# A change to a kernel

A Trainium2 kernel in raw Bass. Each change is traced through the code before it is run; then its result is given, and at the end why.

## The inputs

The reference program's inputs, by name, type and shape:

~~~text
x: float32 [8, 256, 256]
ctx_512: float32 [8, 120, 128]
L0_xattn_Wq: float32 [256, 256]
L0_xattn_bq: float32 [256]
L0_xattn_Wk: float32 [128, 256]
L0_xattn_bk: float32 [256]
L0_xattn_Wv: float32 [128, 256]
L0_xattn_bv: float32 [256]
L0_xattn_Wo: float32 [256, 256]
L0_xattn_bo: float32 [256]
L0_ffn_w_gate: float32 [1024, 256]
L0_ffn_w_up: float32 [1024, 256]
L0_ffn_w_down: float32 [256, 1024]
L1_xattn_ln1_g: float32 [256]
L1_xattn_ln1_b: float32 [256]
L1_xattn_ln2_g: float32 [256]
L1_xattn_ln2_b: float32 [256]
L1_xattn_a1_wq: float32 [16, 256, 32]
L1_xattn_a1_wk: float32 [16, 256, 32]
L1_xattn_a1_wv: float32 [16, 256, 32]
L1_xattn_a1_li1_w: float32 [512, 256]
L1_xattn_a1_li1_b: float32 [256]
L1_xattn_a1_lnx_g: float32 [256]
L1_xattn_a1_lnx_b: float32 [256]
L1_xattn_a1_lny_g: float32 [256]
L1_xattn_a1_lny_b: float32 [256]
L1_xattn_a1_ln3_g: float32 [256]
L1_xattn_a1_ln3_b: float32 [256]
L1_xattn_a1_li2_w: float32 [256, 1024]
L1_xattn_a1_li2_b: float32 [1024]
L1_xattn_a1_li3_w: float32 [1024, 256]
L1_xattn_a1_li3_b: float32 [256]
L1_xattn_a2_wq: float32 [16, 256, 32]
L1_xattn_a2_wk: float32 [16, 128, 32]
L1_xattn_a2_wv: float32 [16, 128, 32]
L1_xattn_a2_li1_w: float32 [512, 256]
L1_xattn_a2_li1_b: float32 [256]
L1_xattn_a2_lnx_g: float32 [256]
L1_xattn_a2_lnx_b: float32 [256]
L1_xattn_a2_lny_g: float32 [128]
L1_xattn_a2_lny_b: float32 [128]
L1_xattn_a2_ln3_g: float32 [256]
L1_xattn_a2_ln3_b: float32 [256]
L1_xattn_a2_li2_w: float32 [256, 1024]
L1_xattn_a2_li2_b: float32 [1024]
L1_xattn_a2_li3_w: float32 [1024, 256]
L1_xattn_a2_li3_b: float32 [256]
L1_ffn_W1: float32 [8, 256, 1024]
L1_ffn_W2: float32 [8, 1024, 256]
L1_ffn_Wg: float32 [256, 8]
L1_ffn_bg: float32 [8]
~~~

## The kernel

This version passes the check below. Parts that the changes do not touch are left out, as marked.

~~~python
from contextlib import ExitStack
import concourse.bass as bass
from concourse import mybir
F32 = mybir.dt.float32
BF16 = mybir.dt.bfloat16
F32R = mybir.dt.float32r
I32 = mybir.dt.int32
ALU = mybir.AluOpType
ACT = mybir.ActivationFunctionType
AX = mybir.AxisListType
P = 128
B, S, D = 8, 256, 256
# ... lines 13 to 18 left out
T = S // P
KC = D // P
HC = INNER // P
TILES = B * T
TOKENS = B * S
NP = B // 2
PT_TILES = 2 * T
PS = 2 * S
# ... lines 27 to 35 left out
L0_UNITS, A1_UNITS, A2_UNITS = 2 * B, 4 * B, 2 * B
TOTAL_AT, ROUND_AT = 4, (6, 9, 12)
FIRST = {"L0": 0, "a1": L0_UNITS, "a2": L0_UNITS + A1_UNITS}
COUNT = {"L0": L0_UNITS, "a1": A1_UNITS, "a2": A2_UNITS}
def build(nc, ins, out):
    ctx = ExitStack()
    with ctx:
# ... lines 43 to 68 left out
        maxT = layer("maxT", [P, S], F32R)
# ... lines 70 to 77 left out
        for a in ("a1", "a2"):
            PP += [f"L1_xattn_{a}_{n}" for n in ("lnx_g", "lnx_b", "lny_g", "lny_b", "ln3_g", "ln3_b", "li2_b")]
# ... lines 80 to 115 left out
        QT0 = [view(r_v, 2048 * p, [KC, PS]) for p in range(NP)]
# ... lines 117 to 133 left out
        PT_FIRST = view(r_a, 0, [4, 2 * S])
        PT_SECOND = {"L0": view(r_a, 6400, [4, 2 * S]), "a1": view(r_w, 3072, [4, 2 * S]), "a2": view(r_k, 0, [4, 2 * S])}
        PT_LATER = view(r_k, 0, [4, 2 * S])
        PM = view(r_a, 2048, [4, 2, P])
        MX = max_rows[:]
        OS = [view(r_a, 3328 + 1024 * k, [2, 2 * S]) for k in range(2)]
        TS = view(r_a, 5376, [2 * S])
        TL = [view(r_a, 3328 + (2 * S + 32) * k, [2 * S + 32]) for k in range(2)]
        TN = [view(r_a, 3328 + 2 * (2 * S + 32) + S * k, [S]) for k in range(2)]
        RT = [view(r_a, at, [2 * S]) for at in (5888, 2048)]
# ... lines 144 to 152 left out
        QT = [view(r_q, 2048 * p, [4, PS]) for p in range(NP)]
# ... lines 154 to 196 left out
        def out_width(n):
            return 2 * S if UNIT_OF[n][0] == "a2" else S
        def both_bank(x):
            return row_bank(2)[:, S * x:S * (x + 1)]
        def values_bank(n, x):
            at = S * x if UNIT_OF[n][0] == "a2" else 0
            return row_bank(2)[:, at:at + S]
        def sums_bank(n, x):
            at = S * x if UNIT_OF[n][0] == "a2" else 0
            return row_bank(3)[:, at:at + S]
# ... lines 207 to 225 left out
        class Route:
            def __init__(self, first, blocks, tiles, small_area, hit_area, wide_area):
                self.first, self.blocks, self.tiles = first, blocks, tiles
                self.eight = [small_area.take(E) for _ in range(8)]
                self.pos, self.lane_of, self.first_of = (small_area.take(tiles) for _ in range(3))
                self.block_e = small_area.take(blocks)
                self.hit = hit_area.take(tiles * blocks).rearrange("p (t b) -> p t b", t=tiles)
                self.own_ids, self.tile_ids = (hit_area.take(tiles * blocks // 2).bitcast(BF16).rearrange("p (t b) -> p t b", t=tiles)
                                               for _ in range(2))
                self.below = hit_area.take(blocks * E).rearrange("p (u e) -> p u e", e=E)
                self.place, self.out_of = (wide_area.take(tiles * E).rearrange("p (t e) -> p t e", e=E) for _ in range(2))
# ... lines 237 to 239 left out
        ps = ctx.enter_context(nc.psum_tensor("ps", [P, 8, 512], F32))
        area_w = Area(r_w, 0, 5120)
        ROUTES = [Route(0, EARLY, EARLY_TILES, area, Area(flat_max, 0, T * P), Area(r_a, 9472, 10432)),
                  Route(EARLY, LATER, TILES, area_w, area_w, area_w)]
        def first_weights(b):
            return (b + 2) % W1_BUFS
        NAMES = ["x_loaded0", "x_loaded1", "x_loaded2", "x_loaded3", "x0_half", "xh0_half", "ctx_loaded", "w0_loaded", "pv_loaded", "bv0_loaded", "bv_loaded",
                 "q_loaded0", "q_loaded1", "q_loaded2", "wo_loaded", "moe_loaded", "a1_loaded", "li_a1_loaded", "a2_loaded",
                 "ctx2_loaded", "li_a2_loaded", "x5_stored", "x5h_stored",
                 "const_ready", "masks_ready", "sel_ready", "pvT_done", "pv_ready", "bkm_ready", "vm_zeroed",
                 "dve_chain", "pool_chain", "var_ready", "rstd_ready",
                 "ctxT_done", "ctxT_ready", "kv0_done", "km_ready", "vm_ready", "xh_ready", "xT_done", "ft_ready", "q0_done", "q0_ready",
                 "wsum_ready", "wtot_done", "wtot_used", "scale_ready", "scaled", "rounded", "tern_ready", "ternT_done", "ternT_ready",
                 "s_done", "half_max", "value_max", "max_ready", "maxT_done", "maxT_ready", "z_done0", "z_done1", "exp_done", "pm_ready", "sums_done", "pv_done", "sums_read", "rec_ready", "tn_ready", "os_ready", "rt_ready", "oT_ready",
                 "xbo_ready", "wo_done", "wo_used", "n1_ready", "n1T_done", "n1T_ready", "gu_done", "silu_done", "hh_done",
                 "hq_ready", "n2_ready", "n2T_done", "n2T_ready", "dn0_done", "x3_ready",
                 "c_xh_ready", "c_xT_done", "c_ftx_ready", "c_fty_ready", "c_done", "c_ready", "y_li1_ready",
                 "li1_done", "xb_ready", "yb_ready", "xh3_ready", "x3T_done", "ft3_ready", "xhq_ready", "xqT_done", "ftq_ready",
                 "r_done", "r_ready", "dn_done", "y_ready", "cxh_ready", "cyT_done", "cyT_ready", "d_lid_ready",
                 "x5_last_stored", "x5h_last_stored", "x5_half", "chosen", "x5_ready", "dn_half", "xh_half", "xT_half", "fq_half", "logits_done", "lg_ready", "x_pre_ready"]
        w2_loaded = ctx.enter_context(nc.semaphore("w2_loaded"))
        sem = {n: layer_sems.enter_context(nc.semaphore(n)) for n in NAMES}
        ENAMES = ["ids_ready", "counts_done", "route_chain", "slots_ready", "lanes_ready", "ids_done", "experts_known",
                  "xhatT_done", "feat_ready", "h_done", "gelu_done", "out_done", "z_ready"]
        es = {n: ctx.enter_context(nc.semaphore("e_" + n)) for n in ENAMES}
        w1_loaded = [ctx.enter_context(nc.semaphore(f"w1_loaded{k}")) for k in range(W1_BUFS)]
        rows_loaded = [ctx.enter_context(nc.semaphore(f"rows_loaded{k}")) for k in range(ROWS)]
        scattered = [ctx.enter_context(nc.semaphore(f"scattered{k}")) for k in range(2)]
        UNIT_OF, TOTAL = {}, L0_UNITS + A1_UNITS + A2_UNITS
        for a in ("L0", "a1", "a2"):
            per = COUNT[a] // B
            for i in range(COUNT[a]):
                UNIT_OF[FIRST[a] + i] = (a, i // per, i % per)
        def queries(n, j, x, t=None):
            a, b, m = UNIT_OF[n]
            q = (QT0 if a == "L0" else QT)[b // 2][32 * j:32 * j + 32]
            m = 2 * m + x if a == "a2" else m
            at = (b % 2) * S
            return q[:, m, at:at + S] if t is None else q[:, m, at + t * P:at + (t + 1) * P]
        def head_reciprocals(n):
            return sa(RS if n % 2 == 0 else LG, HEADS)
        def keys(n, j, x=None):
            a, b, m = UNIT_OF[n]
            if a == "L0":
                k = KM0[32 * j:32 * j + 32]
                return k[:, 2 * m:2 * m + 2, b, :] if x is None else k[:, 2 * m + x, b, :]
            if a == "a1":
                k = KT[b // 2][32 * j:32 * j + 32]
                at = (b % 2) * S
                return k[:, m, at:at + S] if x is None else k[:, m, at + (1 - x) * P:at + (2 - x) * P]
            return KT2[b // 2][32 * j:32 * j + 32, 2 * m + x, b % 2, :]
        def values(n, j, x):
            a, b, m = UNIT_OF[n]
            if a == "L0":
                return VM[0:KV, b, 4 * m + j, x, :]
            if a == "a1":
                return V1[b // 2][:, (b % 2) * T + 1 - x, (4 * m + j) * D1:(4 * m + j + 1) * D1]
            return V2[b][0:KV, (4 * (2 * m + x) + j) * D1:(4 * (2 * m + x) + j + 1) * D1]
        def attended_rows(n):
            a, b, m = UNIT_OF[n]
            q = slice((b % 2) * S, (b % 2 + 1) * S)
# ... lines 301 to 307 stand in the diff
                return PT_FIRST
            return PT_LATER if a == "a1" and n - FIRST["a1"] > MOVED_AT else PT_SECOND[a]
        def nkeys(n):
            return P if UNIT_OF[n][0] == "a1" else KV
        def column(n, x):
            return slice(S * x, S * (x + 1)) if n is None or UNIT_OF[n][0] == "a1" else slice(PS_KV * x, PS_KV * (x + 1))
        with nc.Block() as block:
            @block.sync
            def _(sp):
                def load(name, dst, src):
                    sp.dma_start(dst, src).then_inc(sem[name], 16)
                def chunked(n):
                    return ins[n].rearrange("(c p) n -> p c n", p=P)
                def heads(name, n, dst):
                    for c in range(ins[n].shape[1] // P):
                        load(name, dst[:, c, :].rearrange("p (h d) -> p h d", h=HEADS),
                             ins[n][:, c * P:(c + 1) * P, :].rearrange("h p d -> p h d"))
                def x_load(p):
                    load(f"x_loaded{p}", X[p], x_rows[PS * p:PS * (p + 1), :].rearrange("(t q) n -> q t n", q=P))
                for h, name in enumerate(("x0_half", "x_loaded0")):
                    load(name, X[0][:, 2 * h:2 * h + 2, :], x_rows[S * h:S * (h + 1), :].rearrange("(t q) n -> q t n", q=P))
                load("ctx_loaded", CT[0:KV], ins["ctx_512"].rearrange("b k n -> k b n"))
                load("w0_loaded", wk0, ins["L0_xattn_Wk"])
                load("w0_loaded", wv0, ins["L0_xattn_Wv"])
                load("w0_loaded", wq0, chunked("L0_xattn_Wq"))
                x_load(1)
                for n in PP:
                    c0, m = col[n]
                    load("pv_loaded", pv_rows[c0:c0 + m, :], ins[n].rearrange("(c p) -> c p", p=P))
                def rows(name, k):
                    load(name, bvec[:, k, :], ins[BC[k]].rearrange("(a n) -> a n", a=1).to_broadcast([P, D]))
                rows("bv0_loaded", 0)
                for p in range(2, NP):
                    x_load(p)
                load("q_loaded0", raw[0].rearrange("p (c i) -> p c i", i=D), chunked("L0_ffn_w_gate"))
                load("q_loaded1", raw[1].rearrange("p (c i) -> p c i", i=D), chunked("L0_ffn_w_up"))
                load("q_loaded2", raw[2].rearrange("p (c i) -> p c i", i=INNER), chunked("L0_ffn_w_down"))
                for k in range(1, len(BC)):
                    rows("bv_loaded", k)
                load("wo_loaded", wo0, chunked("L0_xattn_Wo"))
                load("moe_loaded", wg_moe[:], chunked("L1_ffn_Wg"))
                load("moe_loaded", bgt[:], ins["L1_ffn_bg"].rearrange("(a n) -> a n", a=1).to_broadcast([P, E]))
                for n in ("wq", "wk", "wv"):
                    heads("a1_loaded", f"L1_xattn_a1_{n}", W1[n])
                sp.wait_ge(sem["c_done"], 12 * NP)
                for n in ("li1", "li2"):
                    load("li_a1_loaded", LI["a1"][n], chunked(f"L1_xattn_a1_{n}_w"))
                load("ctx2_loaded", CT2[0:KV], ins["ctx_512"].rearrange("b k n -> k b n"))
                for n in ("wk", "wv", "wq"):
                    heads("a2_loaded", f"L1_xattn_a2_{n}", W2[n])
                sp.wait_ge(sem["pv_done"], FIRST["a1"] + MOVED_AT)
                load("li_a1_loaded", LI["a1"]["li3"], chunked("L1_xattn_a1_li3_w"))
                sp.wait_ge(sem["dn_done"], NP)
                for n in ("li1", "li2", "li3"):
                    load("li_a2_loaded", LI["a2"][n], chunked(f"L1_xattn_a2_{n}_w"))
                def second_weights(e):
                    sp.dma_start(W2A[:, e], ins["L1_ffn_W2"][e].rearrange("(c p) n -> p c n", p=P)).then_inc(w2_loaded, 16)
                sp.wait_ge(sem["pv_done"], TOTAL)
                for e in range(6):
                    second_weights(e)
                def rows_store(p, name, half):
# ... lines 369 to 401 left out
            def _(pool):
# ... lines 403 to 408 left out
                def rstd(tiles=PT_TILES, twice=False):
# ... lines 410 to 415 left out
                    if twice:
                        link(pool.tensor_tensor(ve, v, onepe[:, 0:tiles], ALU.mult))
# ... lines 418 to 449 left out
                                   pattern=[[16, 8]], channel_multiplier=-1)
                for x in range(2):
                    last = pool.affine_select(out=own_row[:, x, :], in_=own_row[:, x, :], compare_op=ALU.not_equal, fill=1.0,
                                              base=-2 * x - 1, pattern=[[-32, 4]], channel_multiplier=1)
                last.then_inc(sem["masks_ready"], 1)
                rstd(2)
                rstd(2)
                for p in range(1, NP):
                    rstd()
                pool.wait_ge(sem["bv_loaded"], 16 * (len(BC) - 1))
                def scaled(n, count):
                    pool.wait_ge(sem["rt_ready"], count)
                    pool.wait_ge(sem["os_ready"], n - L0_UNITS + 1)
                    dst, o, r = attended_rows(n)
                    pool.tensor_tensor(dst, o, r, ALU.mult).then_inc(sem["oT_ready"], 1)
                def past_maxima(a, i):
                    if i < COUNT[a]:
                        pool.wait_ge(sem["max_ready"], FIRST[a] + i + 1)
                def divided(n):
                    pool.wait_ge(sem["rec_ready"], n + 1)
                    if n >= 2:
                        pool.wait_ge(sem["oT_ready"], n - 1)
                    heads = TL[n % 2].rearrange("p (x c) -> p x c", x=2)[:, :, 0:S].rearrange("p x (k c) -> p k x c", c=32)[:, :, :, 0:16]
                    rec = head_reciprocals(n).rearrange("p (k x o) -> p k x o", x=2, o=1).to_broadcast([P, S // 32, 2, 16])
                    pool.tensor_tensor(TN[n % 2].rearrange("p (k x d) -> p k x d", x=2, d=16), heads, rec, ALU.mult
                                       ).then_inc(sem["tn_ready"], 1)
                for i in range(L0_UNITS):
                    if i == L0_UNITS - 1:
                        rstd()
                    divided(i)
                    if i in (2, 5, 8, 11):
                        p = (2, 5, 8, 11).index(i)
                        pool.wait_ge(sem["xh_ready"], p + 1)
                        past_maxima("L0", i + 3)
                        pool.tensor_tensor(X[p], X[p], bv("L0_xattn_bo"), ALU.add).then_inc(sem["xbo_ready"], 1)
                rstd()
                rstd()
                rstd(twice=True)
                rstd()
                rstd()
                rstd(twice=True)
                rstd()
                rstd(twice=True)
                rstd()
                rstd(twice=True)
                rstd()
                def causal(n, h):
                    pool.wait_ge(sem["exp_done"], 2 * n + (1 if h == 1 else 2))
                    for x in range(2):
                        q0 = S * x + (1 - x) * P
                        ins_ = pool.affine_select(out=PM[:, 2 * h:2 * h + 2, x, :], in_=weights_buf(n)[:, 2 * h:2 * h + 2, q0:q0 + P],
                                                  compare_op=ALU.is_gt, fill=0.0, base=0, pattern=[[0, 2], [-1, P]],
                                                  channel_multiplier=1)
                        ins_.then_inc(sem["pm_ready"], 1)
                def add_li1(t, a):
                    pool.tensor_tensor(y_all[:, t, :], y_all[:, t, :], bvec[:, BC.index(f"L1_xattn_{a}_li1_b"), :], ALU.add
                                       ).then_inc(sem["y_li1_ready"], 1)
                n0 = FIRST["a1"]
                for i in range(A1_UNITS):
                    if i >= 1:
# ... lines 510 to 515 stand in the diff
                        add_li1(i // 2, "a1")
                    if i == CTX_STATS[-1] + 1:
                        rstd(B)
                def y_plus(p):
                    pool.wait_ge(sem["xb_ready"], p + 1)
                    pool.wait_ge(sem["xh3_ready"], p + 1)
                    link(pool.tensor_tensor(Y[p], Y[p], XB["a1"][p % 2], ALU.add))
                    pool.tensor_tensor(Y[p], Y[p], bv("L1_xattn_a1_li3_b"), ALU.add).then_inc(sem["yb_ready"], 1)
                pool.wait_ge(sem["d_lid_ready"], 1)
# ... lines 525 to 530 stand in the diff
                        rstd()
# ... lines 532 to 538 stand in the diff
                    pool.wait_ge(sem["y_li1_ready"], TILES + t + 1)
                    link(pool.tensor_tensor(x_all[:, t, :], x_all[:, t, :], y_all[:, t, :], ALU.add))
                    pool.tensor_tensor(x_all[:, t, :], x_all[:, t, :], bvec[:, BC.index("L1_xattn_a2_li3_b"), :], ALU.add
                                       ).then_inc(sem["x_pre_ready"], 1)
                for i in range(NP + 1):
                    if i < NP:
                        if i >= 1:
                            rstd()
                        pool.wait_ge(sem["xb_ready"], NP + i + 1)
                        pool.wait_ge(sem["xh3_ready"], NP + i + 1)
                        pool.wait_ge(sem["x_pre_ready"], PT_TILES * (i + 1))
                        pool.tensor_tensor(X[i], X[i], XB["a2"][i % 2], ALU.add).then_inc(sem["yb_ready"], 1)
                    if 1 <= i < NP:
                        rstd()
                    if i == 1:
                        for o, pattern, base, step in ((number, [[P, LATER], [0, E]], 0, 0), (block_row, [[P, LATER]], 0, 0),
                                                       (lane_no, [[1, P]], 0, 0), (own_no, [[0, 1]], 0, 1),
                                                       (tile_row, [[P, TILES], [0, LATER]], -PAD_ID, 0)):
                            pool.iota(o, pattern=pattern, base=base, channel_multiplier=step,
                                      allow_small_or_imprecise_dtypes=True).then_inc(es["ids_ready"], 1)
                def gather(b):
                    n = EARLY_TILES * P if b < EARLY else TOKENS
                    pool.indirect_dma_start(RB[b % ROWS], None, x5_all[0:n, :], bass.IndirectOffsetOnAxis(ap=slot_ids[:, b:b + 1], axis=0),
                                            bounds_check=n - 1, oob_is_err=False).then_inc(rows_loaded[b % ROWS], 16)
                def scatter(b):
                    pool.wait_ge(es["z_ready"], b + 1)
                    pool.indirect_dma_start(out_rows, bass.IndirectOffsetOnAxis(ap=slot_ids[:, b:b + 1], axis=0),
                                            RB[b % ROWS][:, 0:D], None, bounds_check=TOKENS - 1, oob_is_err=False
                                            ).then_inc(scattered[b % 2], 16)
                pool.wait_ge(sem["x5_stored"], 16 * (NP - 1))
                pool.wait_ge(sem["x5h_stored"], 16 * (NP - 1))
                pool.wait_ge(es["slots_ready"], 1)
                gather(0)
                gather(1)
                rstd(2)
                for b in range(2, EARLY):
                    gather(b)
                rstd(2)
                for b in range(BLOCKS):
                    scatter(b)
                    if b == 1:
                        pool.wait_ge(es["slots_ready"], 2)
                        pool.wait_ge(sem["x5_last_stored"], 16)
                        pool.wait_ge(sem["x5h_last_stored"], 16)
                        for k in range(EARLY, ROWS):
                            gather(k)
                    if b >= 1 and b + ROWS - 1 < BLOCKS:
                        pool.wait_ge(scattered[(b - 1) % 2], 16 * ((b - 1) // 2 + 1))
                        gather(b + ROWS - 1)
                for k in range(2):
                    pool.wait_ge(scattered[k], 16 * ((BLOCKS + 1 - k) // 2))
            @block.vector
            def _(dve):
                chain = norms = 0
                def step(ins_):
                    nonlocal chain
                    ins_.then_inc(sem["dve_chain"], 1)
                    chain += 1
                    dve.wait_ge(sem["dve_chain"], chain)
                def stats(src, rows=P, tiles=PT_TILES):
                    nonlocal norms
# ... lines 600 to 603 left out
                    step(ins_)
# ... lines 605 to 612 left out
                def apply(dst, src, k, rows=P, tiles=PT_TILES):
                    dve.wait_ge(sem["rstd_ready"], k + 1)
                    for t in range(tiles):
                        ins_ = dve.tensor_scalar(dst[0:rows, t, :], src[0:rows, t, :], mean_of(k, t, rows), rstd_of(k, t, rows),
                                                 ALU.subtract, ALU.mult)
                    return ins_
                def gained_mean(tmp, src, k, n):
                    g = bvec[:, BC.index(f"L1_xattn_{n}_g"), :]
                    dve.wait_ge(sem["var_ready"], k + 1)
                    for t in range(PT_TILES):
                        ins_ = dve.scalar_tensor_tensor(tmp[:, t, :], src[:, t, :], mean_of(k, t), g, ALU.subtract, ALU.mult)
                    step(ins_)
                def gained_root(tmp, dst, k, n):
                    b = bvec[:, BC.index(f"L1_xattn_{n}_b"), :]
                    dve.wait_ge(sem["rstd_ready"], k + 1)
                    for t in range(PT_TILES):
                        ins_ = dve.scalar_tensor_tensor(dst[:, t, :], tmp[:, t, :], rstd_of(k, t), b, ALU.mult, ALU.add)
                    step(ins_)
                def gained(tmp, dst, src, k, n):
                    gained_mean(tmp, src, k, n)
                    gained_root(tmp, dst, k, n)
# ... lines 634 to 640 left out
                step(dve.tensor_reduce(sel_col[:], own_row[:], AX.X, ALU.add))
                for p in range(NP):
# ... lines 643 to 647 left out
                    else:
                        apply(XHA[p % 2], X[p], k0).then_inc(sem["xh_ready"], 1)
                    if p + 1 < NP:
                        dve.wait_ge(sem[f"x_loaded{p + 1}"], 16)
                        k0 = stats(X[p + 1])
                    if p == 0:
                        for x in range(2):
                            ins_ = dve.tensor_scalar(sel[:, x, :], onesf[:], sel_col[:, x:x + 1], None, ALU.mult)
                        dve.memset(MX, 0.0)
                        ins_.then_inc(sem["sel_ready"], 1)
                        dve.wait_ge(sem["pv_ready"], 1)
                        for m in range(KC):
                            ins_ = dve.tensor_tensor(bk_mask[:, 2 * m:2 * m + 2], par_mask[:],
                                                     pv("L0_xattn_bk", m).to_broadcast([P, 2]), ALU.mult)
                        ins_.then_inc(sem["bkm_ready"], 1)
                        dve.wait_ge(sem["vm_zeroed"], 1)
                        dve.wait_ge(sem["bv0_loaded"], 16)
                    dve.wait_ge(sem["kv0_done"], p + 1)
                    for par in range(2):
                        ins_ = dve.tensor_tensor(
                            VM[0:KV, 2 * p:2 * p + 2, :, par, par * D0:(par + 1) * D0],
                            ps[0:KV, 6, :].rearrange("p (b a k d) -> p b a k d", b=2, k=2, d=D0)[:, :, :, par, :],
                            bvec[0:KV, BC.index("L0_xattn_bv"), :].rearrange("p (o a k d) -> p o a k d", o=1, k=2, d=D0
                                                                             )[:, :, :, par, :].to_broadcast([KV, 2, 8, D0]),
                            ALU.add)
                    ins_.then_inc(sem["vm_ready"], 1)
                def maxima(n):
                    nk = nkeys(n)
                    pp = 1 if nk == P else 2
                    nm = sa(NMX, 8 * pp)
                    for j, count in ((2, 2), (0, 2)) if UNIT_OF[n][0] == "L0" else ((3, 1), (2, 1), (0, 2)):
                        dve.wait_ge(sem["s_done"], 4 * n + (1 if j == 3 else 4))
                        src = ps[:, j:j + count, :]
                        src = src.rearrange("p j (s k) -> p j s k", s=2) if pp == 1 else \
                            src[:, :, 0:4 * KV].rearrange("p j (s k) -> p j s k", s=4)
                        ins_ = dve.tensor_reduce(nm.rearrange("p (j s) -> p j s", j=4)[:, j:j + count, :], src, AX.X, ALU.max, negate=True)
                        if j == (2 if UNIT_OF[n][0] == "L0" else 3):
                            ins_.then_inc(sem["half_max"], 1)
                        elif j == 2:
                            ins_.then_inc(sem["value_max"], 1)
                    dve.wait_ge(sem["half_max"], n + 1)
                    if n >= L0_UNITS:
                        dve.wait_ge(sem["value_max"], n - L0_UNITS + 1)
                    step(ins_)
                    if n >= 1:
                        dve.wait_ge(sem["maxT_done"], n)
                    nm = nm.rearrange("p (j t s) -> p t j s", t=T, j=4)
                    m = MX.rearrange("p t (j s e) -> p t j s e", j=4, e=2)
                    high, low = m[:, :, :, 0:pp, 0], m[:, :, :, 0:pp, 1]
                    step(dve.tensor_copy(high.bitcast(F32R), nm))
                    dve.tensor_tensor(low, nm, high, ALU.subtract).then_inc(sem["max_ready"], 1)
                def inverted(n):
                    dve.wait_ge(sem["pv_done"], n + 1)
                    dve.transpose(TL[n % 2][:, 0:2 * S], row_bank(2)).then_inc(sem["sums_read"], 1)
                    dve.wait_ge(sem["sums_read"], n + 1)
                    sums = TL[n % 2][:, 16:2 * S - 16].rearrange("p (x c) -> p x c", x=2)[:, :, 0:S - 16:32]
                    dve.reciprocal(head_reciprocals(n).rearrange("p (k x) -> p x k", x=2), sums).then_inc(sem["rec_ready"], 1)
                def normalise(n):
                    w = out_width(n)
                    dve.wait_ge(sem["sums_done"], n - L0_UNITS + 1)
# ... lines 708 to 738 stand in the diff
                        if i < count:
                            maxima(FIRST[a] + i)
                        if FIRST[a] + i == TOTAL_AT:
                            dve.wait_ge(sem["wtot_done"], 1)
                            dve.tensor_scalar(mean_w[:], row_bank(0)[:, 0:3], 1.0 / (INNER * D), EPS, ALU.mult, ALU.max
                                              ).then_inc(sem["wtot_used"], 1)
                            dve.wait_ge(sem["wtot_used"], 1)
                            dve.reciprocal(scale_w[:], mean_w[:]).then_inc(sem["scale_ready"], 1)
                        if a == "L0":
                            if 2 <= i < count + 2:
                                inverted(i - 2)
                            if i >= 3:
                                finish(i - 3)
                        elif i >= 2:
                            normalise(FIRST[a] + i - 2)
                            finish(FIRST[a] + i - 2)
                        if i == count:
                            following()
                        if i <= count:
                            between(i)
                def rounding(i):
                    if i == 3:
                        dve.wait_ge(sem["bv_loaded"], 16 * (len(BC) - 1))
                        for n1, n3 in (("a1_li1_b", "a1_li3_b"), ("a2_li1_b", "a2_li3_b")):
                            n1, n3 = (bvec[:, BC.index("L1_xattn_" + n), :] for n in (n1, n3))
                            ins_ = dve.tensor_tensor(n3, n3, n1, ALU.subtract)
                        ins_.then_inc(sem["d_lid_ready"], 1)
                    if i - 1 in ROUND_AT:
                        k = ROUND_AT.index(i - 1)
                        dve.wait_ge(sem["scaled"], k + 1)
                        dve.tensor_scalar(raw[k], raw[k], MAGIC + 1.0, MAGIC - 1.0, ALU.min, ALU.max).then_inc(sem["rounded"], 1)
                def quant_scales(src, am, su, sc):
                    step(dve.tensor_reduce(am, src, AX.X, ALU.max, apply_absolute_value=True))
                    step(dve.tensor_scalar(su, am, EPS, 1.0 / 127.0, ALU.max, ALU.mult))
                    step(dve.reciprocal(sc, su))
                def attended_sum(p):
                    dve.wait_ge(sem["wo_done"], p + 1)
                    dve.wait_ge(sem["xbo_ready"], p + 1)
                    ins_ = dve.tensor_tensor(X[p].rearrange("p (k t) n -> p k (t n)", k=2), wo_banks(p),
                                             X[p].rearrange("p (k t) n -> p k (t n)", k=2), ALU.add)
                    ins_.then_inc(sem["wo_used"], 1)
                def front_stats(p):
                    dve.wait_ge(sem["wo_used"], p + 1)
                    return stats(X[p])
                def front_apply(p, k):
                    step(apply(XHB, X[p], k))
                def front_scales(p):
                    quant_scales(XHB, sa(AM, 4), sa(SU, 4), sa(SC, 4))
                    dve.tensor_scalar(sa(SGT + 4 * (p % 2), 4), sa(SU, 4), mean_w[:, 0:1], None, ALU.mult)
                    dve.tensor_scalar(sa(SUT + 4 * (p % 2), 4), sa(SU, 4), mean_w[:, 1:2], None, ALU.mult)
                def front_quant(p):
                    for t in range(PT_TILES):
                        ins_ = dve.tensor_scalar(XHB[:, t, :], XHB[:, t, :], sa(SC + t, 1), MAGIC, ALU.mult, ALU.add)
                    step(ins_)
                    dve.tensor_scalar(N1, XHB, -MAGIC, 127.0, ALU.add, ALU.min).then_inc(sem["n1_ready"], 1)
                def gated(p, i, j):
                    g = PT_TILES * p + i
                    dve.wait_ge(sem["silu_done"], 2 * g + j + 1)
                    if g >= 2 and j == 0:
                        dve.wait_ge(sem["n2_ready"], g - 1)
                    dve.scalar_tensor_tensor(HH[g % 2][:, j * 512:(j + 1) * 512], bank(0, 2 * j + 1), sa(SUT + 4 * (p % 2) + i, 1), SG[:, j, :],
                                             ALU.mult, ALU.mult).then_inc(sem["hh_done"], 1)
                def hidden_quant(p, i):
# ... lines 802 to 804 left out
                    dve.tensor_scalar(sa(SD + i, 1), sa(SU2, 1), mean_w[:, 2:3], None, ALU.mult)
                    dve.tensor_scalar(HH[g % 2], HH[g % 2], sa(SC2, 1), MAGIC, ALU.mult, ALU.add).then_inc(sem["hq_ready"], 1)
                def down_sum(p, i):
                    dve.wait_ge(sem["dn0_done"], PT_TILES * p + i + 1)
                    dve.scalar_tensor_tensor(X[p][:, i, :], ps[:, 4, (i % 2) * D:(i % 2 + 1) * D], sa(SD + i, 1), X[p][:, i, :],
                                             ALU.mult, ALU.add).then_inc(sem["x3_ready"], 1)
# ... lines 811 to 828 left out
                attention("L0", rounding, front_first)
# ... lines 830 to 946 left out
                def context(i):
                    nonlocal norms, kc
                    if i in CTX_STATS:
# ... lines 950 to 956 left out
                        step(ins_)
# ... lines 958 to 961 left out
                    if i in CTX_APPLY:
                        k = CTX_APPLY.index(i)
                        dve.wait_ge(sem["rstd_ready"], kc + 1)
                        for t in (2 * k, 2 * k + 1):
                            ins_ = dve.tensor_scalar(CT2[0:KV, t, :], CT2[0:KV, t, :], mean_of(kc, t, KV), rstd_of(kc, t, KV),
                                                     ALU.subtract, ALU.mult)
# ... lines 968 to 988 left out
                def choose(p):
# ... lines 990 to 998 left out
                    step(dve.tensor_reduce(sa(LMX, PT_TILES), lg, AX.X, ALU.max))
                    step(dve.tensor_tensor(eq, lg, mx, ALU.is_lt))
                    step(dve.scalar_tensor_tensor(lg, eq, float(E), eb, ALU.mult, ALU.add))
                    step(dve.tensor_reduce(sa(IDX, PT_TILES), lg, AX.X, ALU.min))
# ... lines 1003 to 1009 left out
                def places(k):
# ... lines 1011 to 1017 left out
                    route_step(dve.tensor_scalar(v[0], total, 1.0 / P, ((P - 1.0) / P if later else 0.0) - 0.5 + 0.25 / P, ALU.mult, ALU.add))
                    route_step(dve.tensor_scalar(v[0], v[0], MAGIC, None, ALU.add))
                    route_step(dve.tensor_scalar(v[1], v[0], -MAGIC, float(P), ALU.add, ALU.mult))
# ... lines 1021 to 1043 left out
                    route_step(dve.scalar_tensor_tensor(r.place, r.out_of, (-4.0 if later else 4.0) * TOKENS, r.place, ALU.mult, ALU.add))
                    route_step(dve.tensor_tensor(r.place, r.place, onehot[:, 0:n, :], ALU.mult))
                    route_step(dve.tensor_reduce(r.pos, r.place, AX.X, ALU.add))
                    route_step(dve.tensor_scalar(r.first_of, r.pos, 1.0 / P, MAGIC, ALU.mult, ALU.add))
                    route_step(dve.tensor_scalar(r.first_of, r.first_of, -MAGIC, float(P), ALU.add, ALU.mult))
# ... lines 1049 to 1051 left out
                    dve.tensor_tensor(r.tile_ids, r.hit, tile_row[:, 0:n, 0:nb], ALU.mult)
                    dve.tensor_scalar(r.own_ids, r.hit, own_no, None, ALU.mult)
# ... lines 1054 to 1114 left out
            def _(act):
# ... lines 1116 to 1121 left out
                for p in range(NP):
# ... lines 1123 to 1139 left out
                    for m in range(KC):
                        act.wait_ge(sem["q0_done"], KC * p + m + 1)
                        ins_ = act.activation(QT0[p][:, m, :], ps[:, q0_bank(p, m), :], ACT.Identity, bias=pv("L0_xattn_bq", m), scale=1.0)
                    ins_.then_inc(sem["q0_ready"], 1)
                def max_copy(n):
                    act.wait_ge(sem["maxT_done"], n + 1)
                    act.activation(maxT[:], max_bank()[:, 0:S], ACT.Copy).then_inc(sem["maxT_ready"], 1)
                def exponentials(n):
                    nk = nkeys(n)
                    scale = float(D0) ** -0.5 if UNIT_OF[n][0] == "L0" else float(D1) ** -0.5
# ... lines 1150 to 1153 left out
                def out_copy(n):
                    if n >= 2:
                        act.wait_ge(sem["oT_ready"], n - 1)
                    w = out_width(n)
                    act.wait_ge(sem["pv_done"], n + 1)
                    act.activation(OS[n % 2][:, 0, 0:w], row_bank(2)[:, 0:w], ACT.Copy).then_inc(sem["os_ready"], 1)
                def attention(a, between):
                    for i in range(COUNT[a] + 1):
                        if i < COUNT[a]:
                            if a == "L0" or i >= 1:
                                max_copy(FIRST[a] + i)
                            between(i)
                            exponentials(FIRST[a] + i)
                        if i >= 1 and a != "L0":
                            out_copy(FIRST[a] + i - 1)
                def ternary(i):
# ... lines 1170 to 1172 left out
                    if i + 1 in ROUND_AT:
                        k = ROUND_AT.index(i + 1)
                        act.wait_ge(sem["scale_ready"], 1)
                        act.activation(raw[k], raw[k], ACT.Identity, bias=magic[:], scale=scale_w[:, k:k + 1]).then_inc(sem["scaled"], 1)
# ... lines 1177 to 1180 left out
                attention("L0", ternary)
# ... lines 1182 to 1211 left out
                def gained_copy(dst, src, g, b):
                    for m in range(KC):
                        ins_ = act.activation(dst[:, m, :], src[:, m, :], ACT.Identity, bias=pv(b, m), scale=pv(g, m))
# ... lines 1215 to 1221 left out
                def project_copy(p, k):
                    act.wait_ge(sem["c_done"], 12 * p + k + 1)
                    act.activation((QT, KT, V1)[k // 4][p][:, k % 4, :], project_bank(p, k), ACT.Copy).then_inc(sem["c_ready"], 1)
# ... lines 1225 to 1228 left out
                act.wait_ge(sem["oT_ready"], L0_UNITS)
# ... lines 1230 to 1351 left out
                max_copy(FIRST["a1"])
# ... lines 1353 to 1362 left out
                def ff_inputs(p, at, a):
                    act.wait_ge(sem["x3T_done"], at + p + 1)
                    if p == 0:
                        act.wait_ge(sem["oT_ready"], FIRST[a] + COUNT[a])
# ... lines 1367 to 1390 left out
                for i in range(1, NP + 2):
# ... lines 1392 to 1399 left out
                    if i >= 2:
                        for m in range(4):
                            if i == NP + 1 and m == 1:
                                table(ACT.Exp)
                            if i == NP + 1 and m == 2:
                                max_copy(FIRST["a2"])
                            src = piece_ready()
                            act.activation(QT[i - 2][:, m, :], src, ACT.Copy).then_inc(sem["r_ready"], 1)
# ... lines 1408 to 1434 left out
                def last_copy(h):
# ... lines 1436 to 1438 left out
                    act.activation(FTQ[:, :, S * h:S * (h + 1)], last_rows(h), ACT.Copy).then_inc(sem["fq_half"], 1)
# ... lines 1440 to 1450 left out
            def _(pe):
# ... lines 1452 to 1499 left out
                def scores_of(n, strips, t):
                    a = UNIT_OF[n][0]
# ... lines 1502 to 1513 left out
                def scores(n):
                    a = UNIT_OF[n][0]
                    if a != "L0":
                        if n >= FIRST[a] + 3:
                            pe.wait_ge(sem["sums_read"], n - 2)
                        scores_of(n, (3, 0, 1), 0)
                        if n >= FIRST[a] + 3:
                            pe.wait_ge(sem["os_ready"], n - 2 - L0_UNITS)
# ... lines 1522 to 1525 left out
                    if n >= FIRST[a] + 3:
# ... lines 1527 to 1532 left out
                def max_transposes(n):
                    pe.wait_ge(sem["max_ready"], n + 1)
                    if n > FIRST[UNIT_OF[n][0]]:
# ... lines 1536 to 1544 left out
                def shifts(n):
                    nk = nkeys(n)
                    for x in range(2):
                        for j in (2, 3, 0, 1):
                            ins_ = pe.matmul(key_bank(j)[0:nk, column(None, x)],
                                             sel[32 * j:32 * j + 32, 0 if UNIT_OF[n][0] == "a1" else x, 0:nk],
# ... lines 1551 to 1553 left out
                def keys_and_shifts(n):
                    if n > FIRST[UNIT_OF[n][0]]:
# ... lines 1556 to 1565 left out
                def weights_of(n, j, x):
                    return weights_buf(n)[0:nkeys(n), j, S * x:S * (x + 1)]
                def sum_of(n, j, x):
                    a = UNIT_OF[n][0]
                    ones = onesf[0:nkeys(n), 0:32]
                    return pe.matmul(sums_bank(n, x)[32 * j:32 * j + 32, :], ones, weights_of(n, j, x),
                              start=(a == "a2" or x == 0), stop=(a == "a2" or x == 1), tile_position=(0, 32 * j))
# ... lines 1573 to 1577 left out
                def weighted(n, j, x):
                    a = UNIT_OF[n][0]
                    return pe.matmul(values_bank(n, x)[32 * j:32 * j + 32, :], values(n, j, x), weights_of(n, j, x),
                                     start=(a == "a2" or x == 0), stop=(a == "a2" or x == 1), tile_position=(0, 32 * j))
# ... lines 1582 to 1584 left out
                def sums_and_values(n):
                    a = UNIT_OF[n][0]
                    pe.wait_ge(sem["exp_done"], 2 * n + 2)
                    if n + 2 < FIRST[a] + COUNT[a]:
                        pe.wait_ge(sem["half_max"], n + 3)
                    if n > FIRST[a]:
                        pe.wait_ge(sem["sums_read"], n)
                    if a == "L0":
# ... lines 1593 to 1597 left out
                    if n > FIRST[a]:
                        pe.wait_ge(sem["os_ready"], n - L0_UNITS)
# ... lines 1600 to 1603 left out
                    if n + 2 < FIRST[a] + COUNT[a]:
                        pe.wait_ge(sem["value_max"], n - L0_UNITS + 3)
                    if a == "a1":
                        pe.wait_ge(sem["pm_ready"], 4 * (n - FIRST[a] + 1))
# ... lines 1608 to 1619 left out
                def attention(a, banks_free, following):
                    n0, n1 = FIRST[a], FIRST[a] + COUNT[a]
                    for n in range(n0 - 1, n1):
                        begun = n == n0 - 1 and a != "L0"
                        third = n == n0 and a != "L0"
# ... lines 1625 to 1630 left out
                        if n == n0 - 1:
# ... lines 1632 to 1634 left out
                        if begun:
                            pe.wait_ge(sem["max_ready"], n0 + 2)
                            scores(n0 + 2)
                        if n == n1 - 1:
                            following()
                        if n >= n0:
# ... lines 1641 to 1647 left out
                def output(p):
# ... lines 1649 to 1654 left out
                    pe.wait_ge(sem["oT_ready"], 4 * p + 4)
                    project_rows(wo_banks(p), QT0[p], wo0, KC).then_inc(sem["wo_done"], 1)
# ... lines 1657 to 1728 left out
                attention("L0", first_banks_free, lambda: output(0))
# ... lines 1730 to 1762 left out
                pe.wait_ge(sem["sums_read"], L0_UNITS)
# ... lines 1764 to 1881 left out
                scores(FIRST["a1"])
# ... lines 1883 to 1885 left out
                second_scores(FIRST["a1"])
# ... lines 1887 to 1898 left out
                def attended(p, a, tiles=range(PT_TILES)):
# ... lines 1900 to 1903 left out
                    pe.wait_ge(sem["oT_ready"], FIRST[a] + per * (p + 1))
                    ins_ = project_rows(li1_banks(p, a), QT[p], LI[a]["li1"], HD // P, tiles)
                    if tiles[-1] == PT_TILES - 1:
                        ins_.then_inc(sem["li1_done"], 1)
                def ff_transposes(p, a):
                    pe.wait_ge(sem["xh3_ready"], (0 if a == "a1" else NP) + p + 1)
                    if p == 0:
                        pe.wait_ge(sem["os_ready"], FIRST[a] + COUNT[a] - L0_UNITS)
                        pe.wait_ge(sem["sums_read"], FIRST[a] + COUNT[a])
# ... lines 1913 to 1961 left out
                for i in range(1, NP + 2):
# ... lines 1963 to 1976 left out
                    if i >= 2:
                        pe.wait_ge(sem["ftq_ready"], i - 1)
                        if i == NP + 1:
                            pe.wait_ge(sem["xb_ready"], NP)
                            pe.wait_ge(sem["r_ready"], pieces)
                            scores(FIRST["a2"])
                        for m in range(4):
                            if i == NP + 1 and m == 2:
                                pe.wait_ge(sem["y_ready"], NP)
                                second_scores(FIRST["a2"])
# ... lines 1987 to 2093 left out
                ff_down(NP - 1, "a2", range(0, 2)).then_inc(sem["dn_half"], 1)
# ... lines 2095 to 2125 left out
def kernel(**inputs):
# ... lines 2127 to 2136 left out
    out = nc.dram_tensor("out_0", (B, S, D), F32, kind="ExternalOutput").ap()
# ... lines 2138 to 2140 left out
~~~

## The check

Each version is built for the chip and then run in the instruction-level simulator with its race detector on. The run must end, and the outputs must be finite and agree with the reference within bounds. A version can fail by a data race, a semaphore race, a deadlock, NaN or inf, wrong values, a read of memory that it has not written, or a refusal by the build. The simulator fills memory that was never written with NaN and refuses most reads of bytes that still belong to an earlier tile.

## Change 1, to the kernel above

~~~diff
--- before.py
+++ after.py
@@ -301,7 +301,7 @@
             if a == "a2":
                 return QT[b // 2][:, 2 * m:2 * m + 2, q], OS[n % 2][:, 0, :].rearrange("p (x q) -> p x q", x=2), \
                     RT[n % 2].rearrange("p (x q) -> p x q", x=2)
-            return (QT0 if a == "L0" else QT)[b // 2][:, m, q], OS[n % 2][:, 0, 0:S], RT[n % 2][:, 0:S]
+            return (QT0 if a == "L0" else QT)[b // 2][:, m, q], OS[n % 2][:, 0, 0:S], RT[0][:, 0:S]
         def weights_buf(n):
             a, b, m = UNIT_OF[n]
             if n % 2 == 0:
@@ -510,6 +510,8 @@
                         pool.wait_ge(sem["pv_done"], n0 + i)
                     causal(n0 + i, 1)
                     causal(n0 + i, 0)
+                    if i >= 1:
+                        scaled(n0 + i - 1, i)
                     if i % 2 == 1:
                         pool.wait_ge(sem["c_xh_ready"], i // 8 + 1)
                         past_maxima("a1", i + 2)
@@ -525,6 +527,8 @@
                 for i in range(NP + 1):
                     if i < NP:
                         rstd()
+                        if i == 0:
+                            scaled(n0 + A1_UNITS - 1, A1_UNITS)
                         y_plus(i)
                     if i >= 1:
                         rstd(twice=True)
@@ -532,7 +536,7 @@
                 for t in range(TILES):
                     if t == TILES - 1:
                         rstd()
-                    scaled(FIRST["a2"] + t, t + 1)
+                    scaled(FIRST["a2"] + t, A1_UNITS + t + 1)
                     pool.wait_ge(sem["xhq_ready"], t // PT_TILES + 1)
                     past_maxima("a2", t + 3)
                     add_li1(t, "a2")
@@ -708,31 +712,22 @@
                     dve.transpose(TS[:, 0:w], row_bank(3)[:, 0:w]).then_inc(sem["sums_read"], 1)
                     dve.wait_ge(sem["sums_read"], n + 1)
                     step(dve.reciprocal(sa(RS, w // 32), TS[:, 0:w].rearrange("p (k d) -> p k d", d=32)[:, :, 0]))
-                    if UNIT_OF[n][0] == "a1":
-                        spread_reciprocals(n)
                 def spread_reciprocals(n):
                     a = UNIT_OF[n][0]
                     w = out_width(n)
                     rec = sa(RS, w // 32).rearrange("p (k o) -> p k o", o=1).to_broadcast([P, w // 32, 32])
-                    if a == "a1":
-                        step(dve.transpose(RT[0][:, 0:w], rec))
-                    else:
-                        if n >= 2:
-                            dve.wait_ge(sem["oT_ready"], n - 1)
-                        dve.transpose(RT[n % 2][:, 0:w], rec).then_inc(sem["rt_ready"], 1)
+                    if n > FIRST["a1"]:
+                        dve.wait_ge(sem["oT_ready"], n if a == "a1" else n - 1)
+                    dve.transpose(RT[n % 2 if a == "a2" else 0][:, 0:w], rec).then_inc(sem["rt_ready"], 1)
                 def finish(n):
                     a = UNIT_OF[n][0]
                     if a == "L0":
                         dst, _, _ = attended_rows(n)
                         dve.wait_ge(sem["tn_ready"], n + 1)
                         dve.transpose(dst, TN[n % 2]).then_inc(sem["oT_ready"], 1)
-                    if a == "a1":
-                        dst, o, _ = attended_rows(n)
-                        dve.wait_ge(sem["os_ready"], n - L0_UNITS + 1)
-                        dve.tensor_tensor(dst, o, RT[0][:, 0:S], ALU.mult).then_inc(sem["oT_ready"], 1)
-                    if a == "a2":
+                    else:
                         spread_reciprocals(n)
-                        dve.wait_ge(sem["rt_ready"], n - FIRST["a2"] + 1)
+                        dve.wait_ge(sem["rt_ready"], n - L0_UNITS + 1)
                 def attention(a, between, following):
                     count = COUNT[a]
                     for i in range(count + (3 if a == "L0" else 2)):
~~~

### Trace

1. The hunks, in order.
 - `attended_rows`: the a1 (and L0) third operand becomes `RT[0][:, 0:S]`, in r_a at 5888.
 - Pool a1 loop: `scaled(n0 + i - 1, i)` after the two `causal` calls for i >= 1. It touches OS, RT[0], QT, `rt_ready`, `os_ready` and `oT_ready`.
 - Pool loop after it: `scaled(n0 + A1_UNITS - 1, A1_UNITS)` after the first `rstd()`.
 - Pool a2 loop: the count becomes `A1_UNITS + t + 1`.
 - Vector: `normalise` no longer spreads. `spread_reciprocals` waits on `oT_ready` and increments `rt_ready` for both layers. `finish` drops the a1 multiply and its `os_ready` wait, and waits on `rt_ready`.

2. Addresses. B = 8 gives L0_UNITS 16, A1_UNITS 32, A2_UNITS 16, FIRST a1 = 16 and FIRST a2 = 48. RT[0] is 5888..6400 and RT[1] is 2048..2560. PM is 2048..3072, so RT[1] would overwrite the causal blocks in a1; `spread_reciprocals` avoids that by writing RT[0], and the first hunk reads the same buffer. OS is 3328..5376, TS is 5376..5888 and PT_FIRST is 0..2048. In a1 RT[0] uses 5888..6144, clear of all these. L0's TL and TN end at 3328 + 1088 + 512 = 4928, also clear.

3. Counts. Each a1 or a2 unit increments `rt_ready` once, so unit n brings it to n - 15. In a1, `scaled(16 + i - 1, i)` needs i, and unit 15 + i gives i. The last a1 call, unit 47, needs 32, and 47 - 15 = 32. For a2 at t = 0, unit 48 needs 33 and gets 33; at t = 15, unit 63 needs 48 and gets 48. `finish` waits for n - 15, its own increment. `os_ready` needs n - 15, one per a1/a2 `out_copy`. `oT_ready` gets 16 from L0, then one per unit, so it is n + 1 after unit n. Every count agrees. Pool units cover 16..46 in the loop (i = 1..31) plus 47: all 32.

4. Single RT[0] buffer in a1. Unit 16 has no wait and no Pool reader before it. Unit 17 waits `oT_ready` >= 17, meaning unit 16's multiply has completed. Unit 47 waits for 47, meaning unit 46. Reuse is ordered.

5. The turn to a2. Unit 48 writes RT[0], yet waits only for n - 1 = 47, which covers unit 46 and not unit 47, the last reader of RT[0]. Can unit 47 still be reading? PE's `attended(p, a)` waits `oT_ready` for `FIRST[a] + per * (p + 1)`. `per` is not printed; with 32 units over NP = 4 pairs it must be 8, giving 48 for p = 3. That PE queue later issues `scores(FIRST["a2"])`, and `maxima(48)` waits on `s_done` before the vector engine can reach unit 48. That chain starts at unit 47's completion, so the write is ordered. Unit 49 uses RT[1] and waits for 48; its later readers are covered by n - 1.

6. RS and the spread. `step(dve.reciprocal(sa(RS, ...)))` completes before the transpose reads RS. The transpose completes at the `rt_ready` wait in `finish`, before unit n + 1 rewrites RS. The Trainium skill warns that a same-engine read after write on VectorE needs a semaphore; both have one.

7. OS and QT. `out_copy(n)` waits `oT_ready` >= n - 1, so unit n - 2, the last user of that half, has been multiplied. Pool's `scaled` waits on `os_ready` itself, which replaces the removed vector wait. Pool overwrites unit n's queries in QT. PE's scores of n precede its `pv_done`, which ACT awaits before `os_ready`, so those reads are over. The operands are all SBUF, so GpSimd may take them; the skill forbids it only PSUM.

8. Does Pool block itself in the a1 loop? At trip i it has already waited `pv_done` >= 16 + i, so unit 15 + i has left PE. In `sums_and_values(15 + i)`, PE waited `half_max` for unit 17 + i, so the vector engine had reached `maxima` of its trip i + 1 and passed `between(i)`. Then `normalise(15 + i)` and `finish(15 + i)` remain in that trip. The spread waits for `oT_ready` >= 15 + i, which is unit 14 + i, scaled by Pool at trip i - 1. No cycle. At i = 1: unit 16, no `oT_ready` wait, `rt_ready` 1. At i = 15: unit 30 needs unit 29, scaled at trip 14.

9. At i = 31 PE's `half_max` guard is false (46 + 2 = 48), so `rt_ready` 31 needs vector trip 32, after `between(31)`. Trip 32 has no maxima, and `finish(46)` stands before `following()`. The printed part of `between` waits on Pool only for the context `rstd`, next. Other lines of `between` are left out.

10. Context `rstd(B)` runs at Pool trip c = `CTX_STATS[-1] + 1`, now behind `scaled(15 + c, c)`. Can the vector's `CTX_APPLY` wait sit before that spread? Pool's odd trip c or c - 1 already held `past_maxima("a1", ...)`, reaching at least maxima of vector trip c + 1, so any legal `CTX_APPLY` begins at `between(c + 1)` or later. `finish` of trip c + 1 precedes `between(c + 1)`. Closed.

11. The last a1 multiply sits behind `rstd()` at i = 0. That needs the first pair's ln3 statistics, which rest on `attended(0, "a1")`: `oT_ready` 24, long reached. Whether the statistics fall in `following()` or after the loop, `finish(47)` needs only `oT_ready` 47, from unit 46 at Pool trip 31. Pool then gets `rt_ready` 32. `ff_inputs` on ACT waits for 48 at p == 0, and nothing unit 47 needs comes after that: its `out_copy` is at ACT trip 32, already past. `y_plus` comes behind, needing `xb_ready`, which for the first pair comes before `ff_inputs`; no cycle. The a2 loop has the same shape, `rstd()` before its last `scaled`, with the same dependence.

12. Who loses the old order? The vector engine used to do unit 47's multiply, so later vector writes into OS, RT[0] or QT were ordered by its waits on its own increments. Now they would need a wait on Pool. The ACT inputs are guarded by `oT_ready` 48, and PE's li1 reads by `attended`. The destination of the vector's ln3 apply and similar buffers is left out, so this stays unverified; no printed vector write hits 3328..6400 between unit 47 and the a2 units.

13. Semaphore order on `oT_ready`: the vector gives 16 in L0, Pool the rest. Pool's first a1 increment follows `os_ready` and `rt_ready`, and ACT waits for `L0_UNITS` before its a1 work, so the two increment groups do not mix.

14. Weighing: counts, buffer reuse and both hand-overs close. The riskiest new access is unit 48's write of RT[0] against unit 47's Pool read, closed by `attended`'s `oT_ready` wait ahead of `scores(FIRST["a2"])`. What remains is an unseen vector write over OS or RT[0] just after a1, a possible data race. The forecast is a pass.

Verdict before the run: it passes the check (chance of passing: 82 in 100).

### Result

The version passed the check. It also gave the right result on a Trainium2 chip.

## Why change 1 passed

A near version deadlocked:

~~~text
DeadlockException: Deadlock detected!
simulate(): machine quiescent with 11 timeline(s) still parked — deadlock:
  Core 0: PL waits for DVE, DVE waits for PL.
  Core 0: PL is stuck at I-1027 (EventSemaphore, just before kernel.py:464): rt_ready (Sem170) is 31 and must be >= 32. DVE I-3117 (StreamTranspose, kernel.py:720) would add 1, but comes 7 instructions after I-3107, where DVE is stuck; 16 more instructions would add to it.
  Core 0: DVE is stuck at I-3107 (TensorScalarPtr, kernel.py:619): rstd_ready (Sem134) is 18 and must be >= 19. PL I-1033 (TensorTensor, kernel.py:421) would add 1, but comes 4 instructions after I-1027, where PL is stuck; 20 more instructions would add to it.
[cut]
~~~

From that version to this one:

~~~diff
--- before.py
+++ after.py
@@ -519,5 +519,4 @@
                     if i == CTX_STATS[-1] + 1:
                         rstd(B)
-                scaled(n0 + A1_UNITS - 1, A1_UNITS)
                 def y_plus(p):
                     pool.wait_ge(sem["xb_ready"], p + 1)
@@ -529,4 +528,6 @@
                     if i < NP:
                         rstd()
+                        if i == 0:
+                            scaled(n0 + A1_UNITS - 1, A1_UNITS)
                         y_plus(i)
                     if i >= 1:
~~~

The easiest place to break was the last a1 multiply. `scaled(n0 + A1_UNITS - 1, A1_UNITS)` waits for `rt_ready` 32, which only unit 47's spread supplies. The vector engine reaches `finish(47)` in trip 33 of `attention`, behind trip 32's `following()` and `between(32)`.

The near version placed that `scaled` before `def y_plus(p)`, ahead of the `rstd()` at i = 0. Its message shows Pool parked with `rt_ready` at 31. DVE is parked at I-3107, a TensorScalarPtr, likely the `tensor_scalar` in `apply`, with `rstd_ready` at 18 of 19. DVE's I-3117, the StreamTranspose that would make 32, sits behind it. Pool's I-1033, which would make `rstd_ready` 19, sits behind the `scaled` wait. Each queue's blocked wait holds back the other's increment.

In this version `rstd()` comes first, then `if i == 0:` and `scaled(...)`. Pool gives `rstd_ready` 19, DVE passes its `apply`, spreads unit 47, and `rt_ready` reaches 32. That spread itself needs only `oT_ready` 47, from unit 46, which Pool scaled at trip 31. The deciding rule, that an increment behind a blocked wait in the same queue cannot arrive, comes from the message.

The trace in hindsight. The forecast was right. Step 11 noted the order that decides it, the last multiply behind `rstd()`, but not why that order is needed. One clause there is false: "`finish(47)` needs only `oT_ready` 47". In DVE's queue it also stands behind a wait for `rstd_ready` 19, as the near version shows; Pool's earlier `rstd()` meets it. Step 14 therefore named a different access as riskiest, unit 48's write of RT[0].

The counts recompute: `rt_ready` 32 for unit 47, 33 for unit 48, 48 for unit 63.

Step 5 inferred the unprinted `per` as 8; steps 9, 10, 11 and 12 rested partly on left-out lines. The pass settles step 12's doubt for the simulator's race detector; the chip run showed a right result only.

To carry over. When work moves to another engine's queue, check each blocking wait there against both queues: the increment it awaits must not sit behind a wait that only a later instruction of the waiting queue can satisfy. Here the last unit's wait had to follow the `rstd()` that its producer's queue needed first.
